# A change to a kernel

A Trainium2 kernel in raw Bass. Each change is traced through the code before it is run; then its result is given, and at the end why.

## The inputs

From the reference program:

~~~python
kernel_name = 'mk_recurrent_d1_jaxref_r4_894da2'
_drawn_inputs = setup_inputs
def setup_inputs(seed: int=0):
    np.random.seed(seed)
    _w = jnp.asarray
    def _L0_attn_setup():
        import jax, jax.numpy as jnp
        import numpy as np
        HIDDEN = 512
        KEY = 512
        EPS = 1e-05
        key = jax.random.key(seed)
        k1, k2, k3 = jax.random.split(key, 3)
        B, S = (4, 512)
        x = jax.random.normal(k1, (B, S, HIDDEN), dtype=jnp.float32)
        bq = 1.0 / np.sqrt(HIDDEN)
        qkv = jax.random.uniform(k2, (HIDDEN, KEY * 3), minval=-bq, maxval=bq, dtype=jnp.float32)
        bo = 1.0 / np.sqrt(KEY)
        o_proj = jax.random.uniform(k3, (KEY, HIDDEN), minval=-bo, maxval=bo, dtype=jnp.float32)
        gamma = jnp.ones((HIDDEN,), dtype=jnp.float32)
        beta = jnp.zeros((HIDDEN,), dtype=jnp.float32)
        return {'x': x, 'qkv': qkv, 'o_proj': o_proj, 'gamma': gamma, 'beta': beta}
    _L0_attn_in = _L0_attn_setup()
    def _L0_ffn_setup():
        import jax, jax.numpy as jnp
        import numpy as np
        from jax import lax
        E = 8
        K = 2
        D = 512
        H = 352
        NS = 2
        B, T = (2, 512)
        EPS = 1e-20
        HS = H * NS
        def _silu(v):
            return v * jax.nn.sigmoid(v)
        key = jax.random.key(seed)
        ks = jax.random.split(key, 8)
        s = 0.02
        return {'x': jax.random.normal(ks[0], (B, T, D), jnp.float32), 'router_w': jax.random.normal(ks[1], (E, D), jnp.float32) * 0.006, 'wg': jax.random.normal(ks[2], (E, D, H), jnp.float32) * s, 'wu': jax.random.normal(ks[3], (E, D, H), jnp.float32) * s, 'wd': jax.random.normal(ks[4], (E, H, D), jnp.float32) * s, 'sg': jax.random.normal(ks[5], (D, HS), jnp.float32) * s, 'su': jax.random.normal(ks[6], (D, HS), jnp.float32) * s, 'sd': jax.random.normal(ks[7], (HS, D), jnp.float32) * s}
    _L0_ffn_in = _L0_ffn_setup()
    _d = {'L0_attn_x': _L0_attn_in['x'], 'L0_attn_qkv': _L0_attn_in['qkv'], 'L0_attn_o_proj': _L0_attn_in['o_proj'], 'L0_attn_gamma': _L0_attn_in['gamma'], 'L0_attn_beta': _L0_attn_in['beta'], 'L0_ffn_router_w': _L0_ffn_in['router_w'], 'L0_ffn_wg': _L0_ffn_in['wg'], 'L0_ffn_wu': _L0_ffn_in['wu'], 'L0_ffn_wd': _L0_ffn_in['wd'], 'L0_ffn_sg': _L0_ffn_in['sg'], 'L0_ffn_su': _L0_ffn_in['su'], 'L0_ffn_sd': _L0_ffn_in['sd']}
    _x0 = _d['L0_attn_x']
    _d['L0_attn_x'] = jax.random.normal(jax.random.fold_in(jax.random.key(seed), 1), (4, 1024, 512), dtype=_x0.dtype)
    del _x0
    return _d
def setup_inputs(seed=0):
    import zlib
    import numpy as np
    out = dict(_drawn_inputs(seed))
    spreads = {'L0_attn_gamma': (1.0, 0.6), 'L0_attn_beta': (0.0, 0.8)}
    factors = {'L0_attn_qkv': 8.0,
     'L0_attn_o_proj': 8.0,
     'L0_ffn_router_w': 4.543,
     'L0_ffn_wg': 3.986,
     'L0_ffn_wu': 3.902,
     'L0_ffn_wd': 3.905}
    for name, (base, spread) in spreads.items():
        noise = np.random.default_rng([zlib.crc32(name.encode()), seed]).standard_normal(out[name].shape)
        drawn = base * np.exp(spread * noise) if base else spread * noise
        out[name] = jnp.asarray(drawn.astype(out[name].dtype))
    for name, factor in factors.items():
        out[name] = (out[name] * factor).astype(out[name].dtype)
    return out
~~~

## The kernel

This version passes the check below. Parts that the changes do not touch are left out, as marked.

~~~python
from contextlib import ExitStack
import concourse.bass as bass
from concourse import mybir
F32, F16 = mybir.dt.float32, mybir.dt.float16
I32, U32 = mybir.dt.int32, mybir.dt.uint32
ALU = mybir.AluOpType
ACT = mybir.ActivationFunctionType
AX = mybir.AxisListType.X
P = 128
S_XN = 64.0
S_W = 256.0
S_H = 16.0
S_QKVO = 64.0
S_FOLD = 16.0
S_Q = 4.0
# ... lines 16 to 18 left out
def mixture_attention_kernel(nc, x, qkv, o_proj, gamma, beta, router_w, wg, wu, wd, sg, su, sd, out):
    B, S, D = x.shape
    E, _, H = wg.shape
    N = B * S
    KC = D // P
    NT = N // P
    HC = -(-H // P)
    HP = HC * P
    HR = H - (HC - 1) * P
    NS = sg.shape[1] // H
    SLOT_TILES = 2 * NT + E - 1
    X_FLAT = x.rearrange("b s d -> (b s) d")
    OUT_FLAT = out.rearrange("b s d -> (b s) d")
    ROW = 2 * D + 16
    xn_rows = nc.dram_tensor("xn_rows", [N, ROW], F16, kind="Internal").ap()
    bias_row = nc.dram_tensor("bias_row", [D], F32, kind="Internal").ap()
# ... lines 35 to 37 left out
    with ExitStack() as ctx:
        def sb(name, shape, dt):
            return ctx.enter_context(nc.sbuf_tensor(name, shape, dt))
        def sem(name):
            return ctx.enter_context(nc.semaphore(name))
        def wait(eng, s, value):
            if not (isinstance(value, int) and value <= 0):
                eng.wait_ge(s, value)
# ... lines 46 to 50 left out
        wide = [ctx.enter_context(nc.psum_tensor(f"pair{i}", [P, 1024], F32)) for i in range(2)]
        banks = [wide[i // 2][:, (i % 2) * 512:(i % 2 + 1) * 512] for i in range(4)]
        banks += [ctx.enter_context(nc.psum_tensor(f"bank{i}", [P, 512], F32)) for i in range(4, 8)]
# ... lines 54 to 65 left out
        bias_v = sb("bias_v", [P, KC], F32)
# ... lines 67 to 98 left out
        w_in, end = carve(0, [E, KC, 2, 2 * H], F16)
        w_down, end = carve(end, [E, HC, 2, D], F16)
# ... lines 101 to 107 left out
        x16, end = carve_ring(end, 2, [ROW], F16)
        xt, end = carve_ring(end, 2, [2, KC, P], F16)
        sbuf, end = carve_ring(end, 2, [H], F32)
        h_parts, end = carve_ring(end, 2, [2, HP], F16)
        ht, end = carve_ring(end, 2, [2, HC, P], F16)
        y_out, end = carve(end, [D], F32)
        xb_at = end
        xb, end = carve_ring(end, 2, [D], F32)
        in_stage_at = end
        in_stage, end = carve_ring(end, 2, [2 * H], F32)
        spare_at = end
        xt_spare, end = carve(end, [2, KC, P], F16)
        xt.append(xt_spare)
        down_stage, end = carve(end, [D], F32)
        spare_end = end
        shared_in, end = carve(end, [NS, KC, 2, 2 * H + E], F16)
        shared_down, end = carve(end, [NS, HC, 2, D], F16)
# ... lines 125 to 130 left out
        DEFERRED = (5, 9, 13, 17, 21, 25)
        USUAL = [n for n in range(NT) if n not in DEFERRED]
        LATE = len(USUAL)
        x_loaded = [sem(f"x_loaded{u}") for u in range(2)]
        fold_stored = sem("fold_stored")
        bias_stored = sem("bias_stored")
# ... lines 137 to 157 left out
        shared_lo = sem("shared_w_lo")
# ... lines 159 to 168 left out
        IN_SPLITS = 2 * NS
        def split_hi(act, n):
            loaded, count, src, target = splits[n]
            act.wait_ge(loaded, count)
            nc.scalar.activation(target(0), src, ACT.Copy, scale=S_W).then_inc(shared_hi, 1)
        def split_lo(dve, n):
            loaded, count, src, target = splits[n]
            dve.wait_ge(shared_hi, n + 1)
            nc.vector.scalar_tensor_tensor(target(1), src, S_W, target(0), ALU.mult, ALU.subtract
                                           ).then_inc(shared_lo, 1)
# ... lines 179 to 183 left out
        def stats(dve, t):
            u = t % 2
            dve.wait_ge(x_loaded[u], (t // 2 + 1) * 16)
            nc.vector.bn_stats(moments[:, u, :], xb[u]).then_inc(stats_step, 1)
            wait_apart(dve, stats_step, 3 * t + 1, norm_consts, NORM_CONSTS)
            nc.vector.bn_aggr(mean_var[:, u, :], moments[:, u, :]).then_inc(stats_step, 1)
            dve.wait_ge(stats_step, 3 * t + 2)
            nc.vector.scalar_tensor_tensor(variances[:, u, :], var_slope[:, :], mean_var[:, u, 1:2], var_floor[:, :],
                                           ALU.mult, ALU.add).then_inc(var_ready, 1)
            nc.vector.tensor_copy(mean[:, t:t + 1], mean_var[:, u, 0:1]).then_inc(stats_step, 1)
# ... lines 194 to 231 left out
        PARTS = ((0, 0), (0, 1), (1, 0))
        def fold_programs():
# ... lines 234 to 262 left out
            ident_ready = sem("ident_ready")
# ... lines 264 to 270 stand in the diff
            affine_kept = sem("affine_kept")
            group_done = sem("fold_group_done")
            hi_done = sem("fold_hi_done")
            lo_done = sem("fold_lo_done")
            small_step = sem("fold_small_step")
            ab_done = sem("ab_done")
            uw_done = sem("uw_done")
            bias_made = sem("bias_made")
# ... lines 279 to 288 stand in the diff
                kind, m, n = groups[g]
                if kind == "turn":
                    return turned[:, m, n], S_QKVO
                if kind == "split_v":
# ... lines 293 to 303 left out
            def sync(sp):
# ... lines 305 to 307 left out
                for i in range(2):
                    rows = slice(i * KC // 2, (i + 1) * KC // 2)
                    sp.dma_start(w_qkv[:, rows, D:2 * D], q_rows[:, rows, D:2 * D]).then_inc(k_loaded[i], 16)
                sp.dma_start(xb[0], X_FLAT[0:P, :]).then_inc(x_loaded[0], 16)
# ... lines 312 to 319 stand in the diff
                    raw, w = ((raw_gate, sg), (raw_up, su))[m]
# ... lines 321 to 324 left out
                for k in range(KC):
                    sp.wait_ge(lo_done, made("split_v", 2, k))
# ... lines 327 to 341 left out
            def store_piece(sp, i):
                if i < 2 * KC:
                    m, n = i // KC, i % KC
# ... lines 345 to 354 stand in the diff
                pool.affine_select(out=ident, in_=ident, compare_op=ALU.not_equal, fill=1.0, base=0,
# ... lines 356 to 373 left out
            def tensor(pe):
# ... lines 375 to 381 left out
                def turn_small():
                    pe.wait_ge(small_loaded, 48)
                    pe.wait_ge(lo_done, made("turn", 1, 1))
                    for c in range(KC):
                        pe.transpose(small[:, c * E:(c + 1) * E], rw[0:E, c * P:(c + 1) * P], ident[0:E, 0:E])
                    pe.transpose(small[:, KC * E:KC * E + 2 * KC], affine_rows[0:2 * KC, :],
                                 ident[0:2 * KC, 0:2 * KC]).then_inc(small_turned, 1)
                def product(m, n):
                    bank = banks[bank_of[on_pe.index(("product", m, n))]]
                    q = m * KC + n
# ... lines 392 to 399 stand in the diff
                        for i, (a, b) in enumerate(PARTS):
                            left, right = ((turned[:, 0, c, a], turned[:, 1, c, b]) if m == 0 else
                                           (v_turned[:, a, c], o_split[:, c, b]))
                            last = pe.matmul(bank[:, :], left[:, n * P:(n + 1) * P], right,
                                             start=(c == 0 and i == 0), stop=(c == KC - 1 and i == 2))
                    last.then_inc(group_done, 1)
                def beta_products():
# ... lines 407 to 416 left out
                def bias_folds():
# ... lines 418 to 427 left out
                    last.then_inc(uw_done, 1)
# ... lines 429 to 434 left out
                for n in range(KC):
# ... lines 436 to 449 stand in the diff
                act.dma_start(affine_rows[KC:2 * KC, :], beta.rearrange("(c p) -> c p", p=P)).then_inc(small_loaded, 16)
                def high(kind, m, n):
                    g = groups.index((kind, m, n))
# ... lines 453 to 459 stand in the diff
                    if (kind, m, n) == ("product", 0, 0):
                        act.wait_ge(affine_kept, 4)
                    nc.scalar.activation(to[:, 0, :], group_source(g), ACT.Copy, scale=scale).then_inc(hi_done, 1)
# ... lines 463 to 470 left out
                for m in range(2):
                    for n in range(KC):
                        high("turn", m, n)
                for k in range(KC):
# ... lines 475 to 496 stand in the diff
                    g = groups.index((kind, m, n))
                    dve.wait_ge(hi_done, g + 1)
                    to, scale = group_target(g)
# ... lines 500 to 506 stand in the diff
                def split_small():
                    dve.wait_ge(affine_kept, 4)
                    v.scalar_tensor_tensor(router_part(1), rw_in, S_W, router_part(0), ALU.mult, ALU.subtract
                                           ).then_inc(small_step, 1)
                    v.tensor_scalar(beta_hi[:, :, 0], affine[:, 1, :], S_AB, None, ALU.mult).then_inc(small_step, 1)
                    dve.wait_ge(small_step, 2)
                    v.scalar_tensor_tensor(beta_hi[:, :, 1], affine[:, 1, :], S_AB, beta_hi[:, :, 0],
                                           ALU.mult, ALU.subtract).then_inc(small_step, 1)
# ... lines 515 to 524 left out
                def keep_bias():
                    dve.wait_ge(uw_done, 2)
                    v.tensor_reduce(uw.rearrange("p a c -> p (a c)"),
                                    small[:, uw_at:uw_at + 4 * KC].rearrange("p (n s) -> p n s", s=2),
                                    AX, ALU.add).then_inc(small_step, 1)
                    dve.wait_ge(small_step, 8)
                    v.scalar_tensor_tensor(bias_q[:, :], uw[:, 0, :], S_Q / (S_AB * S_QKVO),
# ... lines 532 to 568 stand in the diff
                    for bank, col, width in ((g_bank, 0, g_width), (u_bank, u_at, H)):
                        last = pe.matmul(bank[:, 0:width], xt[:, a, c, :], weights(c, b, col, width),
                                         start=(c == 0 and i == 0), stop=(c == KC - 1 and i == 2))
            return last
        def down(pe, ht, weights, bank, start, stop):
            for c in range(HC):
                for i, (a, b) in enumerate(PARTS):
                    last = pe.matmul(bank[:, :], ht[:, a, c, :], weights(c, b),
# ... lines 577 to 587 left out
        QT = S // P
# ... lines 589 to 607 left out
        def make_gates(dve):
# ... lines 609 to 617 left out
            gate_link(dve, v.tensor_tensor(gate[:, 1, :], g2, z, ALU.mult))
# ... lines 619 to 625 stand in the diff
            rank_bank, count_bank, token_bank = banks[5], banks[7], banks[5]
# ... lines 627 to 647 left out
            def routed_in(s):
                return range(USUAL[s] + 1, USUAL[s + 1] + 1) if s + 1 < LATE else ()
            def normal_in(s):
                return routed_in(s + 1)
# ... lines 652 to 656 left out
            def in_chunks(s):
                if s not in FULL:
                    return ()
                i, n = FULL.index(s), len(FULL)
                return range(i * E * KC // n, (i + 1) * E * KC // n)
            def down_chunks(s):
                return (s,) if s < E * HC else ()
# ... lines 664 to 669 left out
            W = SLOT_TILES
            RING = 3
# ... lines 672 to 859 left out
            with nc.Block() as block:
                @block.sync
                def _(sp):
# ... lines 863 to 937 left out
                    for s in range(NT):
# ... lines 939 to 953 left out
# ... lines 954 to 959 stand in the diff
# ... lines 960 to 1046 left out
                @block.tensor
# ... lines 1048 to 1053 stand in the diff
                            for i, (a, b) in enumerate(PARTS):
                                last = pe.matmul(logit_bank[d % 2][:, 0:E], xt[t % 3][:, a, c, :],
                                                 router_part(b)[:, c, :],
                                                 start=(c == 0 and i == 0), stop=(c == KC - 1 and i == 2))
                        last.then_inc(late_logits_done, 1)
# ... lines 1059 to 1096 left out
                    for s in range(NT):
                        for b in range(2):
# ... lines 1099 to 1101 left out
                            if s == 0:
                                fold_banks_free(pe, b)
                                pe.wait_ge(shared_lo, 2 * (b + 1))
                            unit_in(n, b)
                            if s > 0:
                                if s == 1:
# ... lines 1108 to 1113 stand in the diff
                                        late_router(DEFERRED.index(t))
# ... lines 1115 to 1152 left out
                def _(act):
                    def x_high(t):
                        u = t % 2
                        act.wait_ge(xn_ready, t + 1)
                        act.wait_ge(xn_stored[u], t // 2 * 16)
                        act.wait_ge(x_turned[(t - 2) % 3], ((t - 2) // 3 + 1) * 16)
                        keep_x_high(u)
                    def silu(n, b):
                        act.wait_ge(gu_done, n + 1)
                        wait(act, h_lo, n - 1)
                        t = (USUAL + list(DEFERRED))[n // 2]
                        nc.scalar.activation(sbuf[b], g_banks[b][:, 0:H], ACT.Silu,
                                             scale=unit[:, t, 0:1]).then_inc(silu_done, 1)
                    def h_high(n, b):
                        act.wait_ge(h_ready, n + 1)
                        wait(act, h_turned[b], n // 2 * 16)
                        nc.scalar.copy(h_parts[b][:, 0, 0:H], sbuf[b]).then_inc(h_hi, 1)
                    def in_high(i):
                        if i == 26:
                            act.wait_ge(fold_stored, 2 * KC * 16)
                        act.wait_ge(in_loaded[i % 2], (i // 2 + 1) * 32)
                        nc.scalar.activation(w_in_part(i, 0), in_stage[i % 2], ACT.Copy, scale=S_W).then_inc(in_hi, 1)
                    def down_high(i):
                        act.wait_ge(down_loaded, (i + 1) * 16)
                        nc.scalar.activation(w_down_part(i, 0), down_stage[0:down_rows(i % HC), :], ACT.Copy,
                                             scale=S_W).then_inc(down_hi, 1)
                    def y_copy(t):
# ... lines 1180 to 1194 stand in the diff
                            nc.scalar.activation(e2, g2, ACT.Exp).then_inc(exp_done, 1)
# ... lines 1196 to 1203 stand in the diff
                            x_high(t)
# ... lines 1205 to 1215 stand in the diff
                            act.wait_ge(h_turned[u], NT * 16)
                        else:
                            wait(act, slot_h_turned[u], k * 16)
                        nc.scalar.copy(h_parts[u][:, 0, 0:H], sbuf[u]).then_inc(slot_h_hi, 1)
# ... lines 1220 to 1247 left out
                def _(dve):
                    v = nc.vector
                    def hidden(n, b):
                        dve.wait_ge(silu_done, n + 1)
                        t = (USUAL + list(DEFERRED))[n // 2]
                        v.scalar_tensor_tensor(sbuf[b], u_banks[b][:, 0:H], unit[:, t, 1:2], sbuf[b],
                                               ALU.mult, ALU.mult).then_inc(h_ready, 1)
                    def h_low(n, b):
                        dve.wait_ge(h_hi, n + 1)
                        v.tensor_tensor(h_parts[b][:, 1, 0:H], sbuf[b], h_parts[b][:, 0, 0:H], ALU.subtract
                                        ).then_inc(h_lo, 1)
                    def in_low(i):
                        dve.wait_ge(in_hi, i + 1)
                        v.scalar_tensor_tensor(w_in_part(i, 1), in_stage[i % 2], S_W, w_in_part(i, 0),
                                               ALU.mult, ALU.subtract).then_inc(in_lo, 1)
                    def down_low(i):
                        dve.wait_ge(down_hi, i + 1)
                        v.scalar_tensor_tensor(w_down_part(i, 1), down_stage[0:down_rows(i % HC), :], S_W,
                                               w_down_part(i, 0), ALU.mult, ALU.subtract).then_inc(down_lo, 1)
                    def keep_logits(s):
                        t = USUAL[s]
                        v.tensor_scalar(logits[:, t, :], g_banks[0][:, H:H + E], unit[:, t, 0:1], None, ALU.mult
                                        ).then_inc(logits_kept, 1)
                    def keep_late_logits(d):
                        t = DEFERRED[d]
# ... lines 1273 to 1286 stand in the diff
                        for t in normal_in(s)[1:]:
                            stats(dve, t)
# ... lines 1289 to 1297 stand in the diff
                            down_low(i)
                        routing(dve, s, 0)
                        hidden(2 * s + 1, 1)
# ... lines 1301 to 1309 stand in the diff
                        v.scalar_tensor_tensor(sbuf[u], u_banks[u][:, 0:H], slot_unit[u][:, 1:2], sbuf[u],
# ... lines 1311 to 1320 left out
        def stage4():
# ... lines 1322 to 1327 left out
            G_GROUP, G_STEP = {6: 0, 9: 1, 12: 2}, {0: 3, 1: 4, 3: 5, 5: 6, 7: 7}
# ... lines 1329 to 1359 left out
            s_shifted = sem("s_shifted")
# ... lines 1361 to 1370 left out
            pv_done = sem("pv_done")
# ... lines 1372 to 1379 left out
            g_made = sem("g_made")
            xn_made = sem("xn_made")
            inv_ready = sem("inv_ready")
            s_made = sem("s_made")
# ... lines 1384 to 1389 stand in the diff
                return t // QT * QT + tile_of(t)
# ... lines 1391 to 1399 left out
            with nc.Block() as block:
                @block.sync
                def _(sp):
# ... lines 1403 to 1422 left out
                    def pass_on(t):
                        store_tile(t)
                        if t + X_AHEAD < NT:
                            load_x(t + X_AHEAD)
# ... lines 1427 to 1442 left out
                    for b in range(B):
                        early_part(b)
                        for n in range(QT):
# ... lines 1446 to 1451 left out
                            if n > 2:
# ... lines 1453 to 1461 stand in the diff
                    pool.wait_ge(causal_zeroed, 1)
                    pool.affine_select(out=causal, in_=causal, compare_op=ALU.is_ge, fill=-3e38, base=0,
                                       pattern=[[-1, P]], channel_multiplier=1).then_inc(causal_ready, 1)
                    def gather(t):
                        u = t % 2
                        for n in range(2):
                            wait(pool, y_loaded[n][u], t // 2 * 16)
# ... lines 1469 to 1486 left out
                        pool.tensor_tensor(c["res", u], c["s", t % S_AHEAD], c["x", t % X_AHEAD], ALU.add).then_inc(res_ready, 1)
# ... lines 1488 to 1491 left out
                    for b in range(B):
# ... lines 1493 to 1497 left out
                        for n in range(QT):
                            if n in BEGIN_STEP:
# ... lines 1500 to 1506 stand in the diff
                    def project(b, g_):
# ... lines 1508 to 1510 left out
                        if 2 <= g_ < 6:
                            wait(pe, exp_done, b * QT - 1 + (g_ - 2) // 2)
# ... lines 1513 to 1544 left out
                    def weigh(t):
                        i = tile_of(t)
                        pe.wait_ge(p_turned[t % 3], (t // 3 + 1) * 32)
                        wait(pe, s_made, t - 1)
                        if t % QT == 0:
                            pe.wait_ge(proj_lo, (t // QT + 1) * PG)
                        for k in range(i + 1):
                            for n, (a, r) in enumerate(PARTS):
# ... lines 1553 to 1558 stand in the diff
                            project(b, g_)
                            if g_ in WEIGH_GROUP and b > 0:
                                weigh(b * QT + WEIGH_GROUP[g_])
                            if g_ == PG - 2:
                                scores(b * QT)
                        for n in range(QT):
# ... lines 1565 to 1567 left out
                            if n + 1 == QT and b + 1 < B:
                                continue
# ... lines 1570 to 1576 stand in the diff
                        is_v, h, n = proj_group(g_)
# ... lines 1578 to 1581 left out
                        else:
                            wait(act, proj_lo, b * PG + z_free(g_))
# ... lines 1584 to 1607 left out
                    def end(t):
                        u = t % 2
                        act.wait_ge(f_ready, t + 1)
                        wait(act, g_made, t - 1)
                        nc.scalar.activation(c["th", u], c["f", u], ACT.Tanh, scale=0.5).then_inc(tanh_done, 1)
# ... lines 1613 to 1646 left out
                def _(dve):
# ... lines 1648 to 1671 left out
                    def end(t):
                        dve.wait_ge(tanh_done, t + 1)
                        wait(dve, o_made, t - QT + 1)
                        v.scalar_tensor_tensor(g[:, t % QT, :], c["th", t % 2], 1.0, c["f", t % 2], ALU.add, ALU.mult
                                               ).then_inc(g_made, 1)
                    def combine_first(t):
                        u, row = t % 2, c["s", t % S_AHEAD]
                        dve.wait_ge(exp_done, t + 1)
                        v.reciprocal(c["inv", u], sums[:, t % 4:t % 4 + 1]).then_inc(inv_ready, 1)
                        dve.wait_ge(xn_made, t + 1)
                        v.tensor_tensor(row, row, bias_rows, ALU.add).then_inc(s_shifted, 1)
                    def combine(t):
                        u, row = t % 2, c["s", t % S_AHEAD]
                        dve.wait_ge(inv_ready, t + 1)
                        dve.wait_ge(s_shifted, t + 1)
                        dve.wait_ge(pv_done, t + 1)
                        v.scalar_tensor_tensor(row, pv_banks[u][:, :], c["inv", u][:, 0:1], row,
                                               ALU.mult, ALU.add).then_inc(s_made, 1)
                        dve.wait_ge(g_made, t + 1)
# ... lines 1691 to 1696 stand in the diff
                            if g_ == PG - 1:
# ... lines 1698 to 1705 left out
                            if g_ in G_GROUP:
                                end(b * QT + G_GROUP[g_])
                        for n in range(QT):
# ... lines 1709 to 1725 stand in the diff
        'L0_ffn_wg', 'L0_ffn_wu', 'L0_ffn_wd', 'L0_ffn_sg', 'L0_ffn_su', 'L0_ffn_sd']
# ... lines 1727 to 1745 left out
~~~

## The check

Each version is built for the chip and then run in the instruction-level simulator with its race detector on. The run must end, and the outputs must be finite and agree with the reference within bounds. A version can fail by a data race, a semaphore race, a deadlock, NaN or inf, wrong values, a read of memory that it has not written, or a refusal by the build. The simulator fills memory that was never written with NaN and refuses most reads of bytes that still belong to an earlier tile.

## Change 1, to the kernel above

~~~diff
--- before.py
+++ after.py
@@ -264,7 +264,8 @@
             q_loaded = [sem(f"q_loaded{n}") for n in range(KC)]
             k_loaded = [sem(f"k_loaded{i}") for i in range(2)]
             v_loaded = [sem(f"v_loaded{i}") for i in range(2)]
-            rest_loaded = sem("o_beta_loaded")
+            beta_loaded = sem("beta_loaded")
+            o_loaded = sem("o_loaded")
             small_loaded = sem("small_loaded")
             small_turned = sem("small_turned")
             v_moved = [sem(f"v_moved{i}") for i in range(2)]
@@ -279,10 +280,10 @@
             turns = [("turn", m, n) for m in range(2) for n in range(KC)]
             products = [("product", m, n) for m in range(2) for n in range(KC)]
             on_pe = turns + products
-            groups = (turns + [("split_v", 2, k) for k in range(KC)] + products[:1]
-                      + [("split_o", 0, k) for k in range(KC)] + products[1:5] + products[7:] + products[5:7])
-            bank_of = list(range(2 * KC)) + [4, 0, 1, 2, 6, 7, 4, 3]
-            rows_before = (0, 1, 2, 3, 0, 0, 0, 4)
+            groups = (turns + [("split_v", 2, k) for k in range(KC)] + products[:2]
+                      + [("split_o", 0, k) for k in range(KC)] + products[2:])
+            bank_of = list(range(2 * KC)) + [4, 6, 7, 0, 1, 4, 6, 7]
+            rows_before = (0, 0, 0, 1, 2, 0, 0, 0)
             def made(kind, m, n):
                 return groups.index((kind, m, n)) + 1
             def group_target(g):
@@ -312,8 +313,8 @@
                 for i in range(2):
                     rows = slice(i * KC // 2, (i + 1) * KC // 2)
                     sp.dma_start(w_qkv[:, rows, 2 * D:3 * D], q_rows[:, rows, 2 * D:3 * D]).then_inc(v_loaded[i], 16)
-                sp.dma_start(beta_rows, beta.partition_broadcast(P)).then_inc(rest_loaded, 16)
-                sp.dma_start(w_o, o_proj.rearrange("(c p) n -> p c n", p=P)).then_inc(rest_loaded, 16)
+                sp.dma_start(beta_rows, beta.partition_broadcast(P)).then_inc(beta_loaded, 16)
+                sp.dma_start(w_o, o_proj.rearrange("(c p) n -> p c n", p=P)).then_inc(o_loaded, 16)
                 sp.dma_start(xb[1], X_FLAT[P:2 * P, :]).then_inc(x_loaded[1], 16)
                 def load_in(n):
                     b, m = n // 2, n % 2
@@ -345,10 +346,9 @@
                     sp.wait_ge(lo_done, made("product", m, n))
                     sp.dma_start(folded[:, i * 2 * D:(i + 1) * 2 * D],
                                  fold[:, m, n].rearrange("p s d -> p (s d)")).then_inc(fold_stored, 16)
-                elif i == 2 * KC:
-                    sp.wait_ge(bias_made, 2)
-                    sp.dma_start(bias_row.rearrange("(c p) -> p c", p=P), bias_v[:, :],
-                                 allow_slow_non_contiguous=True).then_inc(bias_stored, 16)
+            def store_bias(sp):
+                bias_row_kept(sp)
+                sp.dma_start(bias_row.rearrange("(c p) -> c p", p=P), affine_rows[0:KC, :]).then_inc(bias_stored, 16)
             def gpsimd(pool):
                 pool.memset(ident, 0.0).then_inc(zeroed, 1)
                 pool.wait_ge(zeroed, 1)
@@ -392,8 +392,8 @@
                     if m == 1:
                         pe.wait_ge(v_moved[n // 2], 32)
                     wait(pe, ab_done, rows_before[q])
-                    if q == 6:
-                        pe.wait_ge(lo_done, made("product", 0, 0))
+                    if q >= 5:
+                        pe.wait_ge(lo_done, made("product", 0, q - 5))
                     for c in range(KC):
                         if n == 0:
                             pe.wait_ge(lo_done, made("turn", 1, c) if m == 0 else made("split_o", 0, c))
@@ -436,14 +436,23 @@
                     product(0, n)
                     if n == 0:
                         turn_small()
+                beta_products()
                 for n in range(KC):
                     if n == KC - 1:
                         bias_folds()
                     product(1, n)
-                    if n == 0:
-                        beta_products()
             def banks_free(pe, b):
-                pe.wait_ge(lo_done, (made("product", 0, 2), made("product", 1, 3), made("product", 1, 2))[b])
+                pe.wait_ge(lo_done, (made("product", 0, 3), made("product", 1, 0), made("product", 1, 3))[b])
+                if b < 2:
+                    pe.wait_ge(ab_done, b + 3)
+            def turn_bias(pe):
+                pe.wait_ge(bias_made, 2)
+                pe.transpose(small[0:KC, 0:P], bias_v[:, :], ident).then_inc(group_done, 1)
+            def keep_bias_row(act):
+                act.wait_ge(group_done, len(on_pe) + 1)
+                nc.scalar.copy(affine_rows[0:KC, :], small[0:KC, 0:P]).then_inc(hi_done, 1)
+            def bias_row_kept(eng):
+                eng.wait_ge(hi_done, len(groups) + 1)
             def scalar(act):
                 act.dma_start(rw[0:E, :], router_w).then_inc(small_loaded, 16)
                 act.dma_start(affine_rows[0:KC, :], gamma.rearrange("(c p) -> c p", p=P)).then_inc(small_loaded, 16)
@@ -453,7 +462,7 @@
                     if kind == "split_v":
                         act.wait_ge(v_loaded[n // 2], 16)
                     elif kind == "split_o":
-                        act.wait_ge(rest_loaded, 32)
+                        act.wait_ge(o_loaded, 16)
                     else:
                         act.wait_ge(group_done, on_pe.index(groups[g]) + 1)
                     to, scale = group_target(g)
@@ -475,22 +484,23 @@
                     high("split_v", 2, k)
                 keep_small()
                 high("product", 0, 0)
+                high("product", 0, 1)
                 for k in range(KC):
                     high("split_o", 0, k)
                 act.wait_ge(xn_ready, 1)
                 keep_x_high(0)
-                for n in range(1, KC):
-                    high("product", 0, n)
+                high("product", 0, 2)
+                split_hi(act, 0)
+                high("product", 0, 3)
                 high("product", 1, 0)
-                split_hi(act, 0)
                 split_hi(act, 1)
+                high("product", 1, 1)
                 act.wait_ge(xn_ready, 2)
                 keep_x_high(1)
                 split_hi(act, 2)
+                high("product", 1, 2)
                 split_hi(act, 3)
                 high("product", 1, 3)
-                high("product", 1, 1)
-                high("product", 1, 2)
             def vector(dve):
                 v = nc.vector
                 def low(kind, m, n):
@@ -500,7 +510,7 @@
                     v.scalar_tensor_tensor(to[:, 1, :], group_source(g), scale, to[:, 0, :],
                                            ALU.mult, ALU.subtract).then_inc(lo_done, 1)
                 def beta_row(n):
-                    dve.wait_ge(rest_loaded, 32)
+                    dve.wait_ge(beta_loaded, 16)
                     wait(dve, ab_done, n)
                     v.tensor_tensor_reduce(weighed, banks[n][:, :], beta_rows, S_AB, 0.0, ALU.mult, ALU.add,
                                            accum_out=ab[:, 0, n:n + 1]).then_inc(ab_done, 1)
@@ -532,37 +542,39 @@
                                            affine[:, 0, :], ALU.mult, ALU.mult).then_inc(bias_made, 1)
                     v.tensor_scalar(bias_v[:, :], uw[:, 1, :], S_Q / (S_AB * S_QKVO), None, ALU.mult
                                     ).then_inc(bias_made, 1)
-                for m in range(2):
-                    for n in range(KC):
-                        low("turn", m, n)
-                beta_row(0)
+                for n in range(KC):
+                    low("turn", 0, n)
                 stats(dve, 0)
-                beta_row(1)
+                for n in range(KC):
+                    low("turn", 1, n)
                 for k in range(KC):
                     low("split_v", 2, k)
-                split_small()
-                beta_row(2)
                 normalise(dve, 0)
                 low("product", 0, 0)
+                split_small()
+                beta_row(0)
+                beta_row(1)
+                low("product", 0, 1)
                 for k in range(KC):
                     low("split_o", 0, k)
+                low("product", 0, 2)
+                beta_row(2)
+                low("product", 0, 3)
                 beta_row(3)
-                low("product", 0, 1)
-                low("product", 0, 2)
+                split_ab()
                 stats(dve, 1)
-                low("product", 0, 3)
-                split_ab()
+                split_lo(dve, 0)
                 low("product", 1, 0)
-                split_lo(dve, 0)
+                split_lo(dve, 1)
                 normalise(dve, 1)
-                split_lo(dve, 1)
+                low("product", 1, 1)
                 split_lo(dve, 2)
+                low("product", 1, 2)
                 split_lo(dve, 3)
                 low("product", 1, 3)
-                low("product", 1, 1)
-                low("product", 1, 2)
                 keep_bias()
-            return sync, store_piece, gpsimd, tensor, banks_free, scalar, vector
+            return (sync, store_piece, store_bias, gpsimd, tensor, banks_free, turn_bias, scalar, keep_bias_row, bias_row_kept,
+                    vector)
         def gate_up(pe, xt, weights, g_bank, u_bank, g_width=H, u_at=H):
             for c in range(KC):
                 for i, (a, b) in enumerate(PARTS):
@@ -619,7 +631,8 @@
             gate_link(dve, v.tensor_scalar(rstd[:, :], kept[:, :, 0], S_Q, None, ALU.mult))
             v.scalar_tensor_tensor(shift[:, :], mean[:, :], -1.0, rstd[:, :], ALU.mult, ALU.mult).then_inc(gates_made, 1)
         def expert_stages(fold):
-            fold_sync, store_fold, fold_gpsimd, fold_tensor, fold_banks_free, fold_scalar, fold_vector = fold
+            (fold_sync, store_fold, store_bias, fold_gpsimd, fold_tensor, fold_banks_free, turn_bias, fold_scalar, keep_bias_row,
+             bias_row_kept, fold_vector) = fold
             assert NT == KC * E and KC == 4 and HC == 3 and NS == 2
             g_banks, u_banks = (banks[0], banks[2]), (banks[1], banks[3])
             y_bank, logit_bank = (banks[4], banks[6]), (banks[5], banks[7])
@@ -954,6 +967,8 @@
                         turn_h(2 * s)
                         if s % 2 == 1:
                             store_fold(sp, s // 2)
+                        if s == 4:
+                            store_bias(sp)
                         for i in in_chunks(s + 1)[:1]:
                             load_in(i)
                     turn_slot_x(1)
@@ -1048,6 +1063,8 @@
                 def _(pe):
                     def late_router(d):
                         t = DEFERRED[d]
+                        if d == 0:
+                            bias_row_kept(pe)
                         pe.wait_ge(x_turned[t % 3], (t // 3 + 1) * 16)
                         wait(pe, late_logits_kept, d - 1)
                         for c in range(KC):
@@ -1108,6 +1125,8 @@
                                     fold_banks_free(pe, 2)
                                     pe.wait_ge(shared_lo, IN_SPLITS + 2 * (b + 1))
                                 unit_down(n - 2, b)
+                            if n == 2:
+                                turn_bias(pe)
                             if b == 1:
                                 for t in routed_in(s):
                                     if t in DEFERRED:
@@ -1180,15 +1199,31 @@
                         act.wait_ge(y_done, 2 * t + 2)
                         wait(act, y_stored, t * 16)
                         nc.scalar.activation(y_out, y_bank[t % 2][:, :], ACT.Copy, scale=Y_SCALE).then_inc(y_ready, 1)
+                    def first_step():
+                        silu(0, 0)
+                        h_high(0, 0)
+                        for i in in_chunks(0):
+                            in_high(i)
+                        silu(1, 1)
+                        split_hi(act, IN_SPLITS)
+                        split_hi(act, IN_SPLITS + 1)
+                        for t in normal_in(0):
+                            x_high(t)
+                        h_high(1, 1)
+                        split_hi(act, IN_SPLITS + 2)
+                        split_hi(act, IN_SPLITS + 3)
+                        act.wait_ge(shared_lo, IN_SPLITS)
+                        for i in down_chunks(0):
+                            down_high(i)
                     fold_scalar(act)
                     for s in range(NT):
+                        if s == 0:
+                            first_step()
+                            continue
                         silu(2 * s, 0)
                         for i in in_chunks(s)[:1]:
                             in_high(i)
                         h_high(2 * s, 0)
-                        if s == 0:
-                            split_hi(act, IN_SPLITS)
-                            split_hi(act, IN_SPLITS + 1)
                         if s == ROUTING + 3:
                             act.wait_ge(exp_asked, 2)
                             nc.scalar.activation(rest, rest, ACT.Exp).then_inc(exp_done, 1)
@@ -1196,8 +1231,6 @@
                         for t in normal_in(s)[:1]:
                             x_high(t)
                         for i in down_chunks(s):
-                            if s == 0:
-                                act.wait_ge(shared_lo, IN_SPLITS)
                             down_high(i)
                         silu(2 * s + 1, 1)
                         for t in normal_in(s)[1:]:
@@ -1205,11 +1238,9 @@
                         for i in in_chunks(s)[1:]:
                             in_high(i)
                         h_high(2 * s + 1, 1)
-                        if s == 0:
-                            split_hi(act, IN_SPLITS + 2)
-                            split_hi(act, IN_SPLITS + 3)
-                        if s > 0:
-                            y_copy(s - 1)
+                        y_copy(s - 1)
+                        if s == 2:
+                            keep_bias_row(act)
                     def slot_h_high(j, u, k):
                         act.wait_ge(slot_h_ready, j + 1)
                         if early(j, 2):
@@ -1273,14 +1304,34 @@
                         dve.wait_ge(late_logits_done, d + 1)
                         v.tensor_scalar(logits[:, t, :], logit_bank[d % 2][:, 0:E], unit[:, t, 0:1], None, ALU.mult
                                         ).then_inc(late_logits_kept, 1)
+                    def first_step():
+                        for t in normal_in(0):
+                            stats(dve, t)
+                        hidden(0, 0)
+                        keep_logits(0)
+                        h_low(0, 0)
+                        for i in in_chunks(0):
+                            in_low(i)
+                        for t in normal_in(0):
+                            normalise(dve, t)
+                        hidden(1, 1)
+                        split_lo(dve, IN_SPLITS)
+                        split_lo(dve, IN_SPLITS + 1)
+                        h_low(1, 1)
+                        split_lo(dve, IN_SPLITS + 2)
+                        split_lo(dve, IN_SPLITS + 3)
+                        for i in down_chunks(0):
+                            down_low(i)
                     fold_vector(dve)
                     for s in range(NT):
+                        if s == 0:
+                            first_step()
+                            continue
                         for t in normal_in(s)[:1]:
                             stats(dve, t)
-                        if s > 0:
-                            for t in routed_in(s - 1):
-                                if t in DEFERRED:
-                                    keep_late_logits(DEFERRED.index(t))
+                        for t in routed_in(s - 1):
+                            if t in DEFERRED:
+                                keep_late_logits(DEFERRED.index(t))
                         hidden(2 * s, 0)
                         if s < LATE:
                             keep_logits(s)
@@ -1289,9 +1340,6 @@
                         for i in in_chunks(s)[:1]:
                             in_low(i)
                         h_low(2 * s, 0)
-                        if s == 0:
-                            split_lo(dve, IN_SPLITS)
-                            split_lo(dve, IN_SPLITS + 1)
                         for t in normal_in(s):
                             normalise(dve, t)
                         for i in down_chunks(s):
@@ -1301,9 +1349,6 @@
                         for i in in_chunks(s)[1:]:
                             in_low(i)
                         h_low(2 * s + 1, 1)
-                        if s == 0:
-                            split_lo(dve, IN_SPLITS + 2)
-                            split_lo(dve, IN_SPLITS + 3)
                         routing(dve, s, 1)
                     def slot_tile(j, u, k, last):
                         dve.wait_ge(slot_silu_done, j + 1)
@@ -1384,6 +1429,8 @@
             o_made = sem("o_made")
             res_ready = sem("res_ready")
             res_stored = [sem("res_stored0"), sem("res_stored1")]
+            last_added = sem("last_added")
+            halves = [slice(n * D // 2, (n + 1) * D // 2) for n in range(2)]
             def tile_of(t):
                 return (ORDER if t < (B - 1) * QT else LAST_ORDER)[t % QT]
             def place(t):
@@ -1453,9 +1500,12 @@
                                 pass_on(t - 3)
                     pass_on(NT - 3)
                     pass_on(NT - 2)
-                    pass_on(NT - 1)
-                    for u in range(2):
-                        sp.wait_ge(res_stored[u], NT // 2 * 16)
+                    r, u = place(NT - 1) * P, (NT - 1) % 2
+                    for n, cols in enumerate(halves):
+                        sp.wait_ge(last_added, n + 1)
+                        sp.dma_start(OUT_FLAT[r:r + P, cols], c["res", u][:, cols]).then_inc(res_stored[u], 16)
+                    sp.wait_ge(res_stored[1 - u], NT // 2 * 16)
+                    sp.wait_ge(res_stored[u], (NT // 2 + 1) * 16)
                 @block.gpsimd
                 def _(pool):
                     pool.memset(causal, 0.0).then_inc(causal_zeroed, 1)
@@ -1500,7 +1550,7 @@
                                 mix(b * QT + BEGIN_STEP[n])
                             if n > 2:
                                 finish(b * QT + n - 3)
-                    for t in range(NT - 3, NT):
+                    for t in range(NT - 3, NT - 1):
                         finish(t)
                 @block.tensor
                 def _(pe):
@@ -1553,6 +1603,16 @@
                                 last = pe.matmul(pv_banks[t % 2][:, :], c["pt", t % 3][:, a * (i + 1) + k, :], vs[:, k, r, :],
                                                  start=(k == 0 and n == 0), stop=(k == i and n == 2))
                         last.then_inc(pv_done, 1)
+                    def weigh_last(t):
+                        i = tile_of(t)
+                        pe.wait_ge(p_turned[t % 3], (t // 3 + 1) * 32)
+                        wait(pe, s_made, t - 1)
+                        for cols in halves:
+                            for k in range(i + 1):
+                                for n, (a, r) in enumerate(PARTS):
+                                    last = pe.matmul(pv_banks[t % 2][:, cols], c["pt", t % 3][:, a * (i + 1) + k, :],
+                                                     vs[:, k, r, cols], start=(k == 0 and n == 0), stop=(k == i and n == 2))
+                            last.then_inc(pv_done, 1)
                     pe.wait_ge(fold_loaded, QT * 16)
                     for b in range(B):
                         for g_ in range(PG):
@@ -1570,7 +1630,7 @@
                             if n > 1:
                                 weigh(t - 2)
                     weigh(NT - 2)
-                    weigh(NT - 1)
+                    weigh_last(NT - 1)
                 @block.scalar
                 def _(act):
                     def proj_high(b, g_):
@@ -1691,6 +1751,22 @@
                         dve.wait_ge(s_made, t + 1)
                         v.scalar_tensor_tensor(row, row, 0.5 / S_Q, g[:, t % QT, :], ALU.mult, ALU.mult
                                                ).then_inc(o_made, 1)
+                    def combine_last(t):
+                        u, row, res, x_row = t % 2, c["s", t % S_AHEAD], c["res", t % 2], c["x", t % X_AHEAD]
+                        dve.wait_ge(inv_ready, t + 1)
+                        dve.wait_ge(s_shifted, t + 1)
+                        dve.wait_ge(g_made, t + 1)
+                        dve.wait_ge(x_loaded[t % X_AHEAD], (t // X_AHEAD + 1) * 16)
+                        dve.wait_ge(res_stored[u], t // 2 * 16)
+                        for n, cols in enumerate(halves):
+                            dve.wait_ge(pv_done, t + n + 1)
+                            v.scalar_tensor_tensor(row[:, cols], pv_banks[u][:, cols], c["inv", u][:, 0:1], row[:, cols],
+                                                   ALU.mult, ALU.add).then_inc(s_made, 1)
+                            dve.wait_ge(s_made, t + n + 1)
+                            v.scalar_tensor_tensor(row[:, cols], row[:, cols], 0.5 / S_Q, g[:, t % QT, cols], ALU.mult, ALU.mult
+                                                   ).then_inc(o_made, 1)
+                            dve.wait_ge(o_made, t + n + 1)
+                            v.tensor_tensor(res[:, cols], row[:, cols], x_row[:, cols], ALU.add).then_inc(last_added, 1)
                     dve.wait_ge(bias_loaded, 16)
                     for b in range(B):
                         for g_ in range(PG):
@@ -1709,17 +1785,23 @@
                             t = b * QT + n
                             if n > 0:
                                 soften(t)
+                            if t == NT - 1:
+                                combine(t - 4)
                             if n > 2:
                                 combine_first(t - 3)
                             if n > 0:
                                 p_low(t)
-                            if n > 2:
+                            if n > 2 and t != NT - 2:
                                 combine(t - 3)
-                            if n in G_STEP:
+                            if n in G_STEP and t != NT - 1:
                                 end(b * QT + G_STEP[n])
-                    for t in range(NT - 3, NT):
-                        combine_first(t)
-                        combine(t)
+                    combine_first(NT - 3)
+                    combine(NT - 3)
+                    end(NT - 1)
+                    combine_first(NT - 2)
+                    combine(NT - 2)
+                    combine_first(NT - 1)
+                    combine_last(NT - 1)
         expert_stages(fold_programs())
         stage4()
 _INS = ['L0_attn_x', 'L0_attn_qkv', 'L0_attn_o_proj', 'L0_attn_gamma', 'L0_attn_beta', 'L0_ffn_router_w',
~~~

### Trace

1. The hunks in order.
 - Semaphores: `rest_loaded` becomes `beta_loaded` and `o_loaded`.
 - `groups`, `bank_of` and `rows_before` are reordered.
 - The bias store goes through `turn_bias` (PE, `small`), `keep_bias_row` (ACT, `affine_rows`) and `store_bias` (SP).
 - `product` gets a wait for q >= 5; `beta_products` moves; `banks_free` changes.
 - The ACT and DVE fold orders change.
 - `first_step` replaces trip s = 0 on ACT and DVE.
 - Stage 4 handles tile 31 in column halves: `weigh_last`, `combine_last`, `last_added`, two output DMAs. The DVE tail is reordered.

2. Group order. KC = 4. New `groups`: turns 1-8, split_v 9-12, products (0,0) and (0,1) 13-14, split_o 15-18, (0,2) 19, (0,3) 20, (1,0) 21, (1,1) 22, (1,2) 23, (1,3) 24. The ACT `high` calls and the DVE `low` calls follow exactly this order, so `hi_done >= g + 1` and `made(...)` name the right groups.

3. Product banks are 4, 6, 7, 0, 1, 4, 6, 7.
 - q = 0 waits for `made("turn", 1, c)` up to 8, which also frees 6 and 7.
 - q = 3 takes bank 0 with `ab_done >= 1`, after `beta_row(0)`. q = 4 takes bank 1 with `ab_done >= 2`.
 - q = 5, 6, 7 wait for `lo_done` of (0,0), (0,1), (0,2), the former holders of 4, 6, 7.
 All reuse is closed.

4. Can the fold lock up? DVE runs (0,0) low, `split_small`, and beta rows 0 and 1 before PE needs `ab_done >= 1` at q = 3. `split_ab` needs (0,3) and beta row 3, while `bias_folds` stands before product (1,3). The printed waits form no cycle. The bodies of `beta_products` and `bias_folds` and part of `load_in` are left out.

5. `beta_loaded` and `o_loaded` have one DMA each and waits of 16, so each full count belongs to its own DMA.

6. `banks_free` for b = 0 waits for `made("product", 0, 3)` = 20. Unit 0 uses `g_banks[0]` = bank 0 and `u_banks[0]` = bank 1. Bank 1 holds (1,0), group 21. Is bank 1 still being read? The next line is `pe.wait_ge(shared_lo, 2 * (b + 1))`. DVE issues `split_lo(dve, 0)`, `low("product", 1, 0)`, `split_lo(dve, 1)`, so the second `shared_lo` increment comes from an instruction behind the read of bank 1. The Trainium skill's PSUM page calls the VectorE queue strict FIFO, and the vector page has the next op wait for the pipe to empty. The low also waited for the ACT read of (1,0). This closes, though by a thin line. For b = 1, banks 2 and 3 held only turns and beta rows, and `ab_done >= 4` covers them.

7. Bias row. `turn_bias` runs at n = 2, after `bias_made` reaches 2, so the reduction of `small` is past. It writes [4, 128] from `bias_v` [128, 4], with `group_done` = 17 = `len(on_pe) + 1`. `keep_bias_row` at s = 2 copies it and makes `hi_done` 25. `store_bias` at s = 4 waits for 25, and so does `late_router(0)` (t = 5, s = 4) before it writes bank 5. The mapping small[c, p] = bias_v[p, c] matches "(c p) -> c p". Where `ident` and `affine_rows` are placed is left out.

8. `first_step`. ACT: silu 0, h_high 0, in_high, silu 1, splits 4 and 5, x_high(2), h_high 1, splits 6 and 7, down_high(0). DVE: stats(2), hidden 0, logits, h_low 0, in_low, normalise(2), hidden 1, split_lo 4 and 5, h_low 1, split_lo 6 and 7, down_low(0). Each DVE wait is met by an ACT instruction that waits for nothing later on DVE. The `shared_lo` wait for `IN_SPLITS` = 4 before `down_high` is kept. No printed cycle.

9. Stage 4 counts, t = 31, u = 1. `pv_done` stands at 31 and the halves make it 32 and 33. `s_made` and `o_made` go 31 to 33, and the waits `t + n + 1` are 32 and 33. `res_stored[1]` is 15 * 16 = 240 before, and two DMAs bring it to 17 * 16, as the last wait asks. `res_stored[0]` ends at 16 * 16. The counts are right. The new `res` add has all three operands in SBUF, which VectorE may access.

10. DVE tail order: `combine(t - 4)` at t = 31 is combine(27), skipped at t = 30. Next come 28 in that trip, then 29, 30, 31. `end(NT - 1)` now precedes `combine_last`, which waits for `g_made` 32. Every tile is combined once, in order.

11. PSUM in `weigh_last`. The first pass writes `pv_banks[1][:, 0:256]` and its last matmul raises `pv_done` to 32. The second pass starts at once with `pv_banks[1][:, 256:512]`; between the passes PE has no wait. On DVE, n = 0 waits for `pv_done` 32 and reads `pv_banks[u][:, cols]`, columns 0 to 255. Are these different banks? The unsplit `weigh` writes `pv_banks[t % 2][:, :]` with D = 512 fp32 in one matmul, 2048 bytes, and one matmul output fits only one bank. Both halves therefore share one bank, on all four quadrants.

12. Does anything order the DVE read of half 0 against the PE writes of half 1? The waits before it are `inv_ready`, `s_shifted`, `g_made`, `x_loaded`, `res_stored` (240) and `pv_done` 32. None comes from the second pass, which raises only `pv_done` 33. `weigh_last` itself waits for `p_turned` and `s_made` 30, both before its first pass. The accesses are unordered, and the split exists so that they overlap. The Trainium skill's PSUM page says a TensorE write and a VectorE read on one bank and quadrant collide even at disjoint columns, so disjoint columns do not close this.

13. Values alone: the second `start` clears written-bits of the whole bank but not data, and half 0 is already complete, so its sums survive. The fault is the concurrent access, not the accumulation.

14. Weighing. The fold reordering and the bias path close on printed lines, with bank 1 for unit 0 resting on DVE order. The open fault is tile 31: PE writes columns 256 to 511 of the pv bank while DVE may read columns 0 to 255 of it. No semaphore separates them on any schedule. The forecast is a PSUM bank conflict reported as a data race. The remaining doubt is whether the detector judges disjoint columns of one bank.

Verdict before the run: it fails with a data race (chance of passing: 36 in 100).

### Result

The version failed with a data race.

~~~text
PsumBankConflict: PSUM bank conflict (core 0): DVE READ(bank5) and the earlier PE WRITE(bank5) both use PSUM bank 5, partitions 0-31, and nothing orders them: the earlier instruction is PE instruction #6630 and engine DVE is only synchronized with PE instructions through #6609.
Prior Instruction I-11367 :  PE Matmult out=[dt.float32@bank5_set+256:[[512, 128], [1, 256]]] in=[dt.float16@arena_set+22784:[[104112, 128], [1, 256]], dt.float16@arena_set+28288:[[104112, 128], [1, 128]]] start_tensor_calc=False stop_tensor_calc=True tile_size=(128, 128) tile_position=(0, 0)  update:S[pv_done]++1
Current Instruction I-12949 : DVE TensorScalarPtr wait:S[pv_done]>=32 out=[dt.float32@arena_set+29194:[[52056, 128], [1, 256]]] in=[dt.float32@bank5_set:[[512, 128], [1, 256]], dt.float32@arena_set+24581:[[52056, 128], [1, 1]], dt.float32@arena_set+29194:[[52056, 128], [1, 256]]] op0=AluOpType.mult reverse0=False op1=AluOpType.add reverse1=False apply_transpose=False is_tensor_scalar_addr=False is_scalar_tensor_tensor=True is_tensor_tensor_scan=False negate_second_output=False  update:S[s_made]++1
~~~

## Trying a fix

Steps 11 and 12 found this: PE #6630 writes columns 256 on of bank5 while DVE, waiting only for `pv_done` 32, reads the same bank. A repair needs separate banks to keep the overlap; half 1 takes tile 30's `pv_banks` entry after `s_made` 31.

~~~diff
--- before.py
+++ after.py
@@ -1608,8 +1608,9 @@
                         pe.wait_ge(p_turned[t % 3], (t // 3 + 1) * 32)
                         wait(pe, s_made, t - 1)
-                        for cols in halves:
+                        for h, cols in enumerate(halves):
+                            wait(pe, s_made, t - 1 + h)
                             for k in range(i + 1):
                                 for n, (a, r) in enumerate(PARTS):
-                                    last = pe.matmul(pv_banks[t % 2][:, cols], c["pt", t % 3][:, a * (i + 1) + k, :],
+                                    last = pe.matmul(pv_banks[(t + h) % 2][:, cols], c["pt", t % 3][:, a * (i + 1) + k, :],
                                                      vs[:, k, r, cols], start=(k == 0 and n == 0), stop=(k == i and n == 2))
                             last.then_inc(pv_done, 1)
@@ -1761,5 +1762,5 @@
                         for n, cols in enumerate(halves):
                             dve.wait_ge(pv_done, t + n + 1)
-                            v.scalar_tensor_tensor(row[:, cols], pv_banks[u][:, cols], c["inv", u][:, 0:1], row[:, cols],
+                            v.scalar_tensor_tensor(row[:, cols], pv_banks[(t + n) % 2][:, cols], c["inv", u][:, 0:1], row[:, cols],
                                                    ALU.mult, ALU.add).then_inc(s_made, 1)
                             dve.wait_ge(s_made, t + n + 1)
~~~

Half 1 now writes `pv_banks[0]`, whose last reader, `combine(30)`, raises `s_made` to 31 without needing `weigh_last`, so the wait forms no cycle. DVE reads half 0 from `pv_banks[1]`, which PE has finished. The increment to 32 follows DVE's own wait for 31. The two entries are likely distinct banks, as their definition is left out. A later fault in the halved output or in values could still show. Chance of passing: 88 in 100.

The patched version passed the check.

The run confirms that no access conflict remains under this check; the patched version was not run on a chip. The patch cures the fault: the halves go to different `pv_banks` entries, and the added wait protects tile 30's result. It gives up the overlap of half 1's matmuls with the read of `pv_banks[0]` in `combine(30)`; the multiply by `g` that follows there may still overlap them. That the two entries are separate banks rested on a left-out definition, as the forecast said.

## Why change 1 failed

The deciding rule is on the Trainium skill's PSUM page: TensorE and VectorE must not use one bank and quadrant together, even at disjoint columns. Before the change, `weigh` raised `pv_done` once, after the whole tile, and `combine` waited for that.

By that page, a chip would be harmed when the accesses overlap: `PSUM_COLLISION` and, in most cases, wrong data for the reader.

The trace in hindsight. The forecast was right and reached the real cause; steps 11 and 12 decided it and hold. The result settles the doubt in step 14: the detector does judge disjoint columns of one bank. Step 8 says too much where it has each DVE wait met by an ACT instruction: `stats` waits for `x_loaded`, which a DMA raises, and for `stats_step`, which DVE raises itself; the failure did not turn on it. Step 6 gives the vector page's general rule without its exception, by which a next op that is not held starts before the pipe is empty. Steps 4 and 7 leave parts to unprinted lines (the bodies of `split_ab`, `beta_products` and `bias_folds`, the placement of `ident` and `affine_rows`), so what `split_ab` needs beyond step 4's (0,3) and beta row 3 cannot be checked on printed lines. The patched version keeps the fold and bias changes, and the check found no fault in them.

To carry over. When a change lets two of TensorE, ScalarE and VectorE work on different parts of one PSUM result, check that the parts lie in different banks or quadrants, or that a semaphore orders the accesses, since disjoint columns of one bank and quadrant still collide.
